# FiLM-conditioned attention and MLP, multi-head attention, and expert-choice mixture of experts

A Trainium2 kernel in raw Bass, and a series of changes to it. Each change is traced through the code, then its result is given.

The kernel writes one instruction queue per engine by hand and orders the queues only by counting semaphores. After a FiLM-conditioned attention and MLP block, `run_pairs` walks the eight head pairs of the second attention. Each pair has eight units, four batches by two heads, and the four compute engines run the same slots: 3 to 9 of pair -1 as the prologue, then 2 to 9 in a `Fori` over pairs 0 to 6 and 2 to 9 of pair 7 as the tail. In a slot TensorE writes scores, transposes and products to PSUM banks, ScalarE copies and exponentiates, VectorE reduces and normalizes, and GpSimd squares and scales the raw queries and keys. Wait thresholds are computed from the pair and the slot; routing by threshold search and eight experts follow.

## The inputs

The reference program's inputs, by name, type and shape:

~~~text
x: float32 [4, 256, 128]
cond_1024: float32 [4, 128]
L0_cond_norm1_w: float32 [128]
L0_cond_film1_w: float32 [128, 256]
L0_cond_film1_b: float32 [256]
L0_cond_q_w: float32 [128, 128]
L0_cond_q_b: float32 [128]
L0_cond_k_w: float32 [128, 128]
L0_cond_k_b: float32 [128]
L0_cond_v_w: float32 [128, 128]
L0_cond_v_b: float32 [128]
L0_cond_proj_w: float32 [128, 128]
L0_cond_proj_b: float32 [128]
L0_cond_norm2_w: float32 [128]
L0_cond_film2_w: float32 [128, 256]
L0_cond_film2_b: float32 [256]
L0_cond_mlp_w1: float32 [128, 512]
L0_cond_mlp_b1: float32 [512]
L0_cond_mlp_w2: float32 [512, 128]
L0_cond_mlp_b2: float32 [128]
L1_cond_W_ada: float32 [128, 128]
L1_cond_b_ada: float32 [128]
L1_cond_ln1_g: float32 [128]
L1_cond_ln1_b: float32 [128]
L1_cond_Wqkv: float32 [3072, 128]
L1_cond_qn_g: float32 [64]
L1_cond_qn_b: float32 [64]
L1_cond_kn_g: float32 [64]
L1_cond_kn_b: float32 [64]
L1_cond_Wout: float32 [128, 1024]
L1_cond_mlp_g: float32 [128]
L1_cond_mlp_b: float32 [128]
L1_cond_Wgate: float32 [8, 128]
L1_cond_fc1s: float32 [8, 512, 128]
L1_cond_b1s: float32 [8, 512]
L1_cond_fc2s: float32 [8, 128, 512]
L1_cond_b2s: float32 [8, 128]
~~~

## The kernel

This version passes the check below. Parts that the changes do not touch are left out, as marked.

~~~python
import concourse.bass as bass
from concourse import mybir
from contextlib import ExitStack
B, N, D = 4, 256, 128
TOK = B * N
P = 128
NT = TOK // P
TB = N // P
FF = 4 * D
FC = FF // P
H, HD = 16, 64
NP = H // 2
UP = 2 * B
E, DD = 8, 512
EC = DD // P
CAP = TOK // E
GR = P // E
VD = HD + 1
EPS0, EPS1 = 1e-6, 1e-5
SCALE0 = float(D) ** -0.5
COLS = {}
for _name, _n in (("norm1_w", 1), ("film1_b", 2), ("q_b", 1), ("k_b", 1), ("v_b", 1), ("norm2_w", 1),
                  ("film2_b", 2), ("mlp_b1", FC), ("b_ada", 1), ("ln1_g", 1), ("ln1_b", 1), ("qn_g", 1),
                  ("qn_b", 1), ("kn_g", 1), ("kn_b", 1), ("mlp_g", 1), ("mlp_b", 1), ("b1s", E * EC)):
    COLS[_name] = sum(n for _, n in COLS.values()), _n
NCOL = sum(n for _, n in COLS.values())
SHIFTS = [28] + list(range(24, -1, -4))
NR = len(SHIFTS)
CONST32 = {"ident": (0, P), "iota": (P, P), "step": (2 * P, NR)}
NCONST = 2 * P + NR
def in_range(p, dp):
    return not isinstance(p, int) or 0 <= p + dp < NP
def has_unit(p, s):
    return not isinstance(p, int) or 0 <= UP * p + s < UP * NP
def wait(eng, semaphore, value):
    if not isinstance(value, int) or value > 0:
        eng.wait_ge(semaphore, value)
def run_pairs(eng, slot_):
    for s in range(3, 2 + UP):
        slot_(-1, s)
    with eng.Fori(0, NP - 1) as p:
        for s in range(2, 2 + UP):
            slot_(p, s)
    for s in range(2, 2 + UP):
        slot_(NP - 1, s)
def conditioned_sequence_kernel(nc, x, cols, cond, film1_w, film2_w, wqkvp0, w_ada, mlp_w1, mlp_w2, rows,
                                wqkv, wout, wgate, fc1, fc2, b2s, const32, consti, constm, out):
    f32, bf16, f16, i32 = mybir.dt.float32, mybir.dt.bfloat16, mybir.dt.float16, mybir.dt.int32
    ALU, ACT, AX = mybir.AluOpType, mybir.ActivationFunctionType, mybir.AxisListType
    ds = bass.ds
    ctx = ExitStack()
    with ctx:
        def sb(name, shape, dt=f32):
            return ctx.enter_context(nc.sbuf_tensor(name, shape, dt))
        def sem(name):
            return ctx.enter_context(nc.semaphore(name))
        PS = ctx.enter_context(nc.psum_tensor("banks", [P, 8, 512], f32))
        cols_sb = sb("cols_sb", [P, NCOL])
        cond_sb = sb("cond_sb", [P, B])
        film_w = [sb("film1_sb", [P, 2 * D]), sb("film2_sb", [P, 2 * D])]
# ... lines 61 to 79 left out
        def col(name, i=0):
            o = COLS[name][0] + i
            return cols_sb[:, o:o + 1]
# ... lines 83 to 111 left out
        OH = reuse_b[:, :].bitcast(bf16).rearrange("p (t e c) -> p t e c", t=NT, e=E)
        def part(i):
            return reuse_c[:, i * TOK:(i + 1) * TOK]
        def rows_of(ap):
            return ap.rearrange("p (t d) -> p t d", d=D)
# ... lines 117 to 197 left out
        def tiles(t, b):
            return t[:, b * TB:(b + 1) * TB, :]
        block = ctx.enter_context(nc.Block())
        @block.sync
        def _(sp):
# ... lines 203 to 221 left out
            sp.wait_ge(out_st, 32)
        @block.gpsimd
        def _(pool):
            steps = [0]
            def rstd(dst, tmp, src, scale, eps, done):
                n = src.shape[1]
                nc.gpsimd.tensor_scalar(tmp, src, scale, eps, ALU.mult, ALU.add).then_inc(pool_step, 1)
                steps[0] += 1
                pool.wait_ge(pool_step, steps[0])
                nc.gpsimd.tensor_tensor(dst, tmp, mhalf[:, 0:n], ALU.pow).then_inc(done, 1)
            nc.gpsimd.memset(mhalf[:, :], -0.5).then_inc(mhalf_rdy, 1)
            nc.gpsimd.memset(vv[:, :, :, HD:VD], 1.0).then_inc(ones_rdy, 1)
            nc.gpsimd.memset(zero[:, :], 0.0).then_inc(ones_rdy, 1)
            pool.wait_ge(mhalf_rdy, 1)
            for b in range(B):
                pool.wait_ge(ss_rdy[0], b + 1)
                sl = slice(b * TB, (b + 1) * TB)
                rstd(rs[0][:, sl], var[0][:, sl], ss[0][:, sl], 1.0 / D, EPS0, rs_rdy[0])
            pool.wait_ge(l0_in, 32)
            for b in range(B):
                pool.wait_ge(x_in[b], 16)
                nc.gpsimd.tensor_tensor(tiles(xpb, b), tiles(x0, b),
                                        rows_sb[:, 0:1, :].broadcast_to([P, TB, D]), ALU.add).then_inc(xpb_rdy, 1)
            pool.wait_ge(wsum_rdy, 1)
            nc.gpsimd.tensor_tensor(wqkv_sb[:, :, 0:2, :].rearrange("p a g (h c) -> p a (g h) c", c=HD),
                                    wqkv_sb[:, :, 0:2, :].rearrange("p a g (h c) -> p a (g h) c", c=HD),
                                    wmean[:, :, :].unsqueeze(3).broadcast_to([P, NP, 4, HD]),
                                    ALU.add).then_inc(wc_rdy, 1)
            for b in range(B):
                sl = slice(b * TB, (b + 1) * TB)
                pool.wait_ge(ss_rdy[1], b + 1)
                rstd(rs[1][:, sl], var[1][:, sl], ss[1][:, sl], 1.0 / D, EPS0, rs_rdy[1])
                pool.wait_ge(x1_rdy, b + 1)
                nc.gpsimd.tensor_tensor(tiles(x1b, b), tiles(x1, b),
                                        rows_sb[:, 1:2, :].broadcast_to([P, TB, D]), ALU.add).then_inc(x1b_rdy, 1)
            for b in range(B):
                sl = slice(b * TB, (b + 1) * TB)
                pool.wait_ge(ss_rdy[2], b + 1)
                rstd(rs[2][:, sl], var[2][:, sl], mv[:, 0, sl, 1], 1.0, EPS1, rs_rdy[2])
            def slot_(p, s, late=True, early=True):
                for s0, dp, b in ((2, 0, 3), (4, 1, 0), (6, 1, 1), (8, 1, 2)):
                    if s != s0 or not in_range(p, dp):
                        continue
                    g = 4 * p + 4 * dp + b
                    pool.wait_ge(qkv_copied, 2 * g + 2)
                    raw = qk_raw[:, b * TB:(b + 1) * TB, :]
                    nc.gpsimd.tensor_tensor(qk_sq[:, :, :], raw, raw, ALU.mult).then_inc(sq_rdy, 1)
                    pool.wait_ge(var_rdy, g + 1)
                    nc.gpsimd.tensor_tensor(qk_rs[:, :], qk_var[:, :], mhalf[:, :], ALU.pow).then_inc(rs1_rdy, 1)
                    pool.wait_ge(rs1_rdy, g + 1)
                    nc.gpsimd.tensor_tensor(
                        raw.rearrange("p t (h c) -> p (t h) c", c=HD),
                        raw.rearrange("p t (h c) -> p (t h) c", c=HD),
                        qk_rs[:, :].unsqueeze(2).broadcast_to([P, 4 * TB, HD]), ALU.mult).then_inc(qkn_rdy, 1)
            run_pairs(pool, slot_)
            pool.wait_ge(ss_rdy[3], 1)
            rstd(rs[3][:, :], var[3][:, :], mv[:, 1, :, 1], 1.0, EPS1, rs_rdy[3])
            pool.wait_ge(xn3_rdy, 1)
            nc.gpsimd.tensor_copy(xh[:, 0, :, :], xn[1][:, :, :]).then_inc(xh_rdy, 1)
            pool.wait_ge(xh_rdy, 1)
            nc.gpsimd.tensor_tensor(xh[:, 1, :, :], xn[1][:, :, :], xh[:, 0, :, :],
                                    ALU.subtract).then_inc(xh_rdy, 1)
        def experts_pe(pe, mm, tr):
            pe.wait_ge(out_in, 64)
            pe.wait_ge(ot_rdy, 4 * NP)
            for t in range(NT):
                for a in range(NP):
                    last = mm(PS[:, t // 4, (t % 4) * P:(t % 4 + 1) * P], oT[:, a, t * P:(t + 1) * P],
                              wout_sb[:, a, :], start=(a == 0), stop=(a == NP - 1))
# ... lines 291 to 363 left out
                if e >= 2:
                    f = e - 2
                    pe.wait_ge(y_rdy, f + 1)
                    pe.wait_ge(oht_rdy, f + 1)
                    for t in range(NT):
                        for j in range(3):
                            last = mm(PS[:, 6 + t // 4, (t % 4) * D:(t % 4 + 1) * D],
                                      ohT[:, f % 2, t * P:(t + 1) * P], y3[:, f % 2, j, :],
                                      start=(f == 0 and t % 4 == 0 and j == 0), stop=(f == E - 1 and j == 2),
                                      skip_group_check=True)
                    last.then_inc(sc_mm, 1)
        @block.tensor
        def _(pe):
            mm, tr = nc.tensor.matmul, nc.tensor.transpose
            pe.wait_ge(film_in, 64)
            for i in range(2):
                for j in range(2):
                    o = 4 * (2 * i + j)
                    last = mm(PS[:, 7, o:o + B], film_w[i][:, j * D:(j + 1) * D], cond_sb[:, :],
                              start=True, stop=True)
            last.then_inc(film_mm, 1)
            pe.wait_ge(const_in, 32)
            def transposes(i, src, bank):
                for b in range(B):
                    pe.wait_ge(xn_rdy[i], b + 1)
                    for t in range(TB):
                        last = tr(PS[:, bank(b), t * P:(t + 1) * P], src[:, b * TB + t, :], ident)
                    last.then_inc(t_done[i], 1)
            transposes(0, xn[0], lambda b: b)
            pe.wait_ge(silu_rdy, 1)
            pe.wait_ge(film_rdy, 1)
            mm(PS[:, 7, 0:B], wada_sb[:, :], silu[:, 3, :], start=True, stop=True).then_inc(ada_mm, 1)
            pe.wait_ge(l0_in, 32)
            for b in range(B):
                pe.wait_ge(h_rdy[0], b + 1)
                if b == B - 1:
                    pe.wait_ge(film_rdy, 2)
                h = hT[0][:, b * N:(b + 1) * N]
                mm(PS[:, 4 + b, 0:N], w0[:, 0, :], h, start=True, stop=True)
                mm(PS[:, 4 + b, N:2 * N], w0[:, 1, :], h, start=True, stop=True)
                for t in range(TB):
                    last = mm(PS[:, b, t * P:(t + 1) * P], h[:, t * P:(t + 1) * P], w0[:, 2, :],
                              start=True, stop=True)
# ... lines 407 to 435 left out
            for b in range(B):
                pe.wait_ge(h_rdy[1], b + 1)
                for c in range(FC):
                    last = mm(PS[:, b + 4 * (c // 2), (c % 2) * N:(c % 2 + 1) * N], w1_sb[:, c * P:(c + 1) * P],
                              hT[1][:, b * N:(b + 1) * N], start=True, stop=True)
                    if c % 2:
                        last.then_inc(up_mm, 1)
            for b in range(B):
                pe.wait_ge(gel_rdy, b + 1)
                for t in range(TB):
                    for c in range(FC):
                        last = mm(PS[:, b, t * P:(t + 1) * P],
                                  gel[:, c, b * N + t * P:b * N + (t + 1) * P], w2_sb[:, c, :],
                                  start=(c == 0), stop=(c == FC - 1))
                last.then_inc(down_mm, 1)
            transposes(2, xn[0], lambda b: 4 + b)
            pe.wait_ge(wc_rdy, 1)
            pe.wait_ge(qkvw_in, 16)
            pe.wait_ge(h_rdy[2], B)
            def scores(p, s, b, hh):
                u = UP * p + s
                pe.wait_ge(qk_rdy, 4 * (p + s // UP) + b + 1)
                wait(pe, exp_rdy, u - 1)
                hs = slice(hh * HD, (hh + 1) * HD)
                for t in range(TB):
                    last = mm(PS[:, s % 2, t * N:(t + 1) * N], qT[hs, b, t * P:(t + 1) * P], kT[hs, b, :],
                              start=True, stop=True)
                last.then_inc(s_mm, 1)
            def make_qkv(p, t):
                g = 8 * p + t
                wait(pe, qkv_copied, g)
                h = hT[2][:, t * P:(t + 1) * P]
                pp = slice(p, p + 1) if isinstance(p, int) else ds(p, 1)
                mm(PS[:, 4, 0:2 * P], h, wqkv_sb[:, pp, 0:2, :], start=True, stop=True)
                mm(PS[:, 4, 2 * P:3 * P], h, wqkv_sb[:, pp, 2, :], start=True, stop=True).then_inc(qkv_mm, 1)
            def turn_probs(p, s):
                u = UP * p + s
                pe.wait_ge(exp_rdy, u + 1)
                wait(pe, pt_rdy, u - 1)
                for m in range(TB):
                    for t in range(TB):
                        last = tr(PS[:, 2 + s % 2, m * N + t * P:m * N + (t + 1) * P],
                                  pr[:, s % 2, t, m * P:(m + 1) * P], ident)
                last.then_inc(pt_mm, 1)
            def turn_qk(p, b):
                g = 4 * p + b
                pe.wait_ge(qkn_rdy, g + 1)
                wait(pe, qk_rdy, g)
                for i in range(2):
                    for t in range(TB):
                        last = tr(PS[:, 5, i * N + t * P:i * N + (t + 1) * P], qk_raw[:, b * TB + t, i * P:(i + 1) * P],
                                  ident)
                last.then_inc(qkt_mm, 1)
            def values(p, s):
                u, b, hh = UP * p + s, (s % UP) // 2, s % 2
                pe.wait_ge(pt_rdy, u + 1)
                wait(pe, o_rdy, u)
                for t in range(TB):
                    for m in range(TB):
                        last = mm(PS[:, 6, t * VD:(t + 1) * VD], pT[:, s % 2, m, t * P:(t + 1) * P],
                                  vv[:, b * TB + m, hh, :], start=(m == 0), stop=(m == TB - 1))
                last.then_inc(pv_mm, 1)
            def turn_out(p, b):
                g = 4 * p + b
                pe.wait_ge(o_rdy, 2 * g + 2)
                wait(pe, ot_rdy, g)
                for t in range(TB):
                    last = tr(PS[:, 7, t * P:(t + 1) * P], on[:, b * TB + t, :], ident)
                last.then_inc(ot_mm, 1)
            pe.wait_ge(ones_rdy, 2)
            def slot_(p, s):
                if has_unit(p, s + 1):
                    scores(p, s + 1, (s + 1) % UP // 2, (s + 1) % 2)
                if s >= 3 and in_range(p, 1):
                    make_qkv(p + 1, s - 3)
                if s == 2 and in_range(p, 0):
                    make_qkv(p, UP - 1)
                if has_unit(p, s):
                    turn_probs(p, s)
                for s0, dp, b in ((2, 0, 2), (4, 0, 3), (6, 1, 0), (8, 1, 1)):
                    if s == s0 and in_range(p, dp):
                        turn_qk(p + dp, b)
                if has_unit(p, s - 1):
                    values(p, s - 1)
                if s in (3, 5, 7, 9) and in_range(p, 0):
                    turn_out(p, (s - 3) // 2)
# ... lines 522 to 524 left out
        def _(act):
            av = nc.scalar.activation
            act.dma_start(cols_sb[:, :], cols).then_inc(film_in, 16)
            act.dma_start(cond_sb[:, :], cond).then_inc(film_in, 16)
            act.dma_start(film_w[0][:, :], film1_w).then_inc(film_in, 16)
            act.dma_start(film_w[1][:, :], film2_w).then_inc(film_in, 16)
            act.dma_start(c32[:, :], const32).then_inc(const_in, 16)
            act.dma_start(wada_sb[:, :], w_ada).then_inc(const_in, 16)
            act.wait_ge(film_in, 64)
            av(silu[:, 0, :], cond_sb[:, :], ACT.Exp, scale=-1.0).then_inc(silu_exp, 1)
            def turned(i, bank, scale, bias):
                for b in range(B):
                    act.wait_ge(t_done[i], b + 1)
                    av(hT[i][:, b * N:(b + 1) * N], PS[:, bank(b), 0:N], ACT.Identity, scale=scale(b),
                       bias=bias(b)).then_inc(h_rdy[i], 1)
            act.wait_ge(film_rdy, 1)
            turned(0, lambda b: b, lambda b: fA[0][:, b:b + 1], lambda b: fB[0][:, b:b + 1])
            for b in range(B):
                act.wait_ge(qkv0_mm, b + 1)
                av(qT0[:, b * N:(b + 1) * N], PS[:, 4 + b, 0:N], ACT.Identity, scale=SCALE0, bias=qbs[:, :])
                av(kT0[:, b * N:(b + 1) * N], PS[:, 4 + b, N:2 * N], ACT.Identity,
                   bias=col("k_b")).then_inc(qk0_rdy, 1)
            for b in range(B):
                act.wait_ge(nm0_rdy, b + 1)
                for t in range(TB):
                    last = av(p0[:, b, t, :], PS[:, 4 + b, t * N:(t + 1) * N], ACT.Exp, bias=nm0[:, b, t:t + 1],
                              accum_out=sum0[:, b, t:t + 1])
                last.then_inc(exp0_rdy, 1)
            for b in range(B):
                act.wait_ge(o0_mm, b + 1)
                av(oT0[:, b * N:(b + 1) * N], PS[:, 4 + b, 0:N], ACT.Identity, bias=col("v_b")).then_inc(o0_rdy, 1)
            turned(1, lambda b: 4 + b, lambda b: fA[1][:, b:b + 1], lambda b: fB[1][:, b:b + 1])
            for b in range(B):
                for c in range(FC):
                    if c % 2 == 0:
                        act.wait_ge(up_mm, 2 * b + c // 2 + 1)
                    last = av(gel[:, c, b * N:(b + 1) * N], PS[:, b + 4 * (c // 2), (c % 2) * N:(c % 2 + 1) * N],
                              ACT.Gelu, bias=col("mlp_b1", c))
                last.then_inc(gel_rdy, 1)
            act.wait_ge(film_rdy, 3)
            turned(2, lambda b: 4 + b, lambda b: col("ln1_g"), lambda b: fB[2][:, b:b + 1])
            def copy_qkv(p, t):
                g = 8 * p + t
                act.wait_ge(qkv_mm, g + 1)
                av(qk_raw[:, t, :], PS[:, 4, 0:2 * P], ACT.Copy)
                av(vv[:, t, :, 0:HD], PS[:, 4, 2 * P:3 * P].rearrange("p (h c) -> p h c", c=HD),
                   ACT.Copy).then_inc(qkv_copied, 1)
            def exps(p, s):
                u = UP * p + s
                act.wait_ge(nm_rdy, u + 1)
                wait(act, pt_mm, u - 1)
                for t in range(TB):
                    last = av(pr[:, s % 2, t, :], PS[:, s % 2, t * N:(t + 1) * N], ACT.Exp,
                              bias=nm[:, s % 2, t:t + 1])
                last.then_inc(exp_rdy, 1)
            def norm_qk(p, b):
                g = 4 * p + b
                act.wait_ge(qkt_mm, g + 1)
                av(qT[:, b, :], PS[:, 5, 0:N], ACT.Identity, scale=qg8[:, 0:1], bias=qg8[:, 1:2])
                av(kT[:, b, :], PS[:, 5, N:2 * N], ACT.Identity, scale=col("kn_g"),
                   bias=col("kn_b")).then_inc(qk_rdy, 1)
            def copy_out(p, b):
                g = 4 * p + b
                act.wait_ge(ot_mm, g + 1)
                pp = slice(p, p + 1) if isinstance(p, int) else ds(p, 1)
                av(oT[:, pp, b * N:(b + 1) * N], PS[:, 7, 0:N], ACT.Copy).then_inc(ot_rdy, 1)
            def slot_(p, s):
                if s >= 3 and in_range(p, 1):
                    copy_qkv(p + 1, s - 3)
                if s == 2 and in_range(p, 0):
                    copy_qkv(p, UP - 1)
                if has_unit(p, s + 1):
                    exps(p, s + 1)
                for s0, dp, b in ((2, 0, 2), (4, 0, 3), (6, 1, 0), (8, 1, 1)):
                    if s == s0 and in_range(p, dp):
                        norm_qk(p + dp, b)
                if s in (3, 5, 7, 9) and in_range(p, 0):
                    copy_out(p, (s - 3) // 2)
            act.wait_ge(ones_rdy, 2)
            run_pairs(act, slot_)
            for i in range(2):
                act.wait_ge(x3t_mm, i + 1)
                av(x3T[:, 512 * i:512 * (i + 1)], PS[:, 2 + i, :], ACT.Copy).then_inc(x3t_rdy, 1)
            act.wait_ge(lsub_rdy, 1)
            av(lexp[:, :, :], lsub[:, :, :], ACT.Exp).then_inc(lexp_rdy, 1)
            for i in range(2):
                act.wait_ge(gt_mm, i + 1)
                av(V[:, 512 * i:512 * (i + 1)], PS[:, 5 + i, :], ACT.Copy).then_inc(v_rdy, 1)
            act.wait_ge(nmr_rdy, 1)
            for t in range(NT):
                last = av(xn[1][:, t, :], x3[:, t, :], ACT.Identity, scale=rs[3][:, t:t + 1], bias=nmr[:, t:t + 1])
            last.then_inc(xn3_rdy, 1)
            for i in range(2):
                act.wait_ge(gath_mm, i + 1)
                av(gT[:, 4 * i:4 * i + 4, :], PS[:, i, :].rearrange("p (e c) -> p e c", c=CAP), ACT.Identity,
                   scale=col("mlp_g"), bias=col("mlp_b")).then_inc(g_rdy, 1)
            for e in range(E):
                act.wait_ge(fc1_mm, e + 1)
                if e >= 2:
                    act.wait_ge(fc2_mm, e - 1)
                for c in range(EC):
                    last = av(hid[:, e % 2, c, :], PS[:, e % 2, c * CAP:(c + 1) * CAP], ACT.Gelu_apprx_tanh,
# ... lines 627 to 629 left out
        def _(dve):
            ts, tt, stt = nc.vector.tensor_scalar, nc.vector.tensor_tensor, nc.vector.scalar_tensor_tensor
            red, cp = nc.vector.tensor_reduce, nc.vector.tensor_copy
            steps = [0]
            def link(ins):
                ins.then_inc(dve_step, 1)
                steps[0] += 1
                dve.wait_ge(dve_step, steps[0])
            def squares(i, src, b):
                for t in range(TB):
                    n = b * TB + t
                    if n >= 2 or i:
                        dve.wait_ge(dve_step, steps[0])
                    last = nc.vector.tensor_tensor_reduce(out=sq[:, t, :], in0=src[:, n, :], in1=src[:, n, :],
                                                          scale=1.0, scalar=0.0, op0=ALU.mult, op1=ALU.add,
                                                          accum_out=ss[i][:, n:n + 1])
                last.then_inc(ss_rdy[i], 1)
            def scaled(i, src, dst, b):
                dve.wait_ge(rs_rdy[i], b + 1)
                for t in range(TB):
                    n = b * TB + t
                    last = ts(dst[:, n, :], src[:, n, :], rs[i][:, n:n + 1], None, ALU.mult)
                last.then_inc(xn_rdy[i], 1)
# ... lines 653 to 659 left out
            link(nc.vector.reciprocal(silu[:, 2, :], silu[:, 1, :]))
            tt(silu[:, 3, :], cond_sb[:, :], silu[:, 2, :], ALU.mult).then_inc(silu_rdy, 1)
            ts(film1c[:, 0:1], col("film1_b", 0), 1.0, None, ALU.add)
            ts(film1c[:, 1:2], col("film2_b", 0), 1.0, None, ALU.add)
# ... lines 664 to 672 left out
            dve.wait_ge(ada_mm, 1)
            ts(fB[2][:, :], PS[:, 7, 0:B], col("b_ada"), col("ln1_b"), ALU.add, ALU.add).then_inc(film_rdy, 1)
            for b in range(B):
                dve.wait_ge(qkv0_mm, b + 1)
# ... lines 677 to 681 left out
            for b in range(B):
                dve.wait_ge(exp0_rdy, b + 1)
                link(nc.vector.reciprocal(rec0[:, b, :], sum0[:, b, :]))
                for t in range(TB):
                    last = ts(pn0[:, b, t, :], p0[:, b, t, :], rec0[:, b, t:t + 1], None, ALU.mult)
                last.then_inc(pn0_rdy, 1)
            for b in range(B):
                dve.wait_ge(pt0_mm, b + 1)
                cp(pT0[:, b, :, :], PS[:, b, :].rearrange("p (t m) -> p t m", m=N)).then_inc(pt0_rdy, 1)
            dve.wait_ge(qkvw_in, 16)
            link(red(wsum[:, :, :], wqkv_sb[:, :, 0:2, :].rearrange("p a g (h c) -> p a (g h) c", c=HD), AX.X,
                     ALU.add))
            ts(wmean[:, :, :], wsum[:, :, :], -1.0 / HD, None, ALU.mult).then_inc(wsum_rdy, 1)
            for b in range(B):
                dve.wait_ge(proj_mm, b + 1)
                dve.wait_ge(xpb_rdy, b + 1)
                tt(tiles(x1, b), PS[:, b, 0:N].rearrange("p (t d) -> p t d", d=D), tiles(xpb, b),
                   ALU.add).then_inc(x1_rdy, 1)
                dve.wait_ge(x1_rdy, b + 1)
                if b:
                    dve.wait_ge(ss_rdy[1], b)
                else:
                    dve.wait_ge(ss_rdy[0], B)
                squares(1, x1, b)
            for b in range(B):
                scaled(1, x1, xn[1], b)
            ts(qg8[:, 0:1], col("qn_g"), HD ** -0.5, None, ALU.mult)
            ts(qg8[:, 1:2], col("qn_b"), HD ** -0.5, None, ALU.mult).then_inc(film_rdy, 1)
            def row_stats(i, src, n):
                link(nc.vector.bn_stats(stats[:, i, n, :], src[:, n, :]))
                return nc.vector.bn_aggr(mv[:, i, n, :], stats[:, i, n, :])
            for b in range(B):
                dve.wait_ge(down_mm, b + 1)
                dve.wait_ge(x1b_rdy, b + 1)
                tt(tiles(x2, b), PS[:, b, 0:N].rearrange("p (t d) -> p t d", d=D), tiles(x1b, b),
                   ALU.add).then_inc(x2_rdy, 1)
                dve.wait_ge(x2_rdy, b + 1)
                for t in range(TB):
                    last = row_stats(0, x2, b * TB + t)
                last.then_inc(ss_rdy[2], 1)
            for b in range(B):
                dve.wait_ge(rs_rdy[2], b + 1)
                dve.wait_ge(t_done[0], b + 1)
                for t in range(TB):
                    n = b * TB + t
                    last = ts(xn[0][:, n, :], x2[:, n, :], mv[:, 0, n, 0:1], rs[2][:, n:n + 1], ALU.subtract,
                              ALU.mult)
                last.then_inc(xn_rdy[2], 1)
            def row_max(p, s):
                u = UP * p + s
                dve.wait_ge(s_mm, u + 1)
                wait(dve, exp_rdy, u - 1)
                red(nm[:, s % 2, :], PS[:, s % 2, :].rearrange("p (t m) -> p t m", m=N), AX.X, ALU.max,
                    negate=True).then_inc(nm_rdy, 1)
            def copy_probs(p, s):
                u = UP * p + s
                dve.wait_ge(pt_mm, u + 1)
                wait(dve, pv_mm, u - 1)
                cp(pT[:, s % 2, :, :], PS[:, 2 + s % 2, :].rearrange("p (m n) -> p m n", n=N)).then_inc(pt_rdy, 1)
            def sum_squares(p, b):
                g = 4 * p + b
                dve.wait_ge(sq_rdy, g + 1)
                red(qk_ss[:, :], qk_sq[:, :, :].rearrange("p t (h c) -> p (t h) c", c=HD), AX.X,
                    ALU.add).then_inc(qkss_rdy, 1)
                dve.wait_ge(qkss_rdy, g + 1)
                wait(dve, rs1_rdy, g)
                ts(qk_var[:, :], qk_ss[:, :], 1.0 / HD, EPS1, ALU.mult, ALU.add).then_inc(var_rdy, 1)
            def normalize(p, s):
                u, b, hh = UP * p + s, (s % UP) // 2, s % 2
                dve.wait_ge(pv_mm, u + 1)
                o = PS[:, 6, 0:TB * VD].rearrange("p (t c) -> p t c", c=VD)
                wait(dve, o_rdy, u - 1)
                nc.vector.reciprocal(rec[:, s % 2, :], o[:, :, HD]).then_inc(rec_rdy, 1)
                dve.wait_ge(rec_rdy, u + 1)
                tt(on[:, b * TB:(b + 1) * TB, hh * HD:(hh + 1) * HD], o[:, :, 0:HD],
                   rec[:, s % 2, :].unsqueeze(2).broadcast_to([P, TB, HD]), ALU.mult).then_inc(o_rdy, 1)
            def slot_(p, s):
                if has_unit(p, s + 1):
                    row_max(p, s + 1)
                for s0, dp, b in ((3, 0, 3), (5, 1, 0), (7, 1, 1), (9, 1, 2)):
                    if s == s0 and in_range(p, dp):
                        sum_squares(p + dp, b)
                if has_unit(p, s):
                    copy_probs(p, s)
                if has_unit(p, s - 1):
                    normalize(p, s - 1)
            run_pairs(dve, slot_)
            for i in range(2):
                dve.wait_ge(wo_mm, i + 1)
                tt(x3[:, 4 * i:4 * i + 4, :], PS[:, i, :].rearrange("p (t d) -> p t d", d=D),
                   x2[:, 4 * i:4 * i + 4, :], ALU.add).then_inc(x3_rdy, 1)
                dve.wait_ge(x3_rdy, i + 1)
                for t in range(4):
                    last = row_stats(1, x3, 4 * i + t)
            last.then_inc(ss_rdy[3], 1)
            dve.wait_ge(lg_mm, 1)
# ... lines 778 to 780 left out
            dve.wait_ge(lexp_rdy, 1)
            link(red(lsum[:, :], lexp[:, :, :], AX.X, ALU.add))
            link(nc.vector.reciprocal(lrec[:, :], lsum[:, :]))
            link(tt(gate[:, :, :].rearrange("p e t -> p t e"), lexp[:, :, :],
                    lrec[:, :].unsqueeze(2).broadcast_to([P, NT, E]), ALU.mult))
            cp(gx[:, :, :, :], gate[:, :, :].rearrange("p e t -> p t e").unsqueeze(3).broadcast_to([P, NT, E, GR]))\
                .then_inc(gx_rdy, 1)
# ... lines 788 to 799 left out
            dve.wait_ge(rs_rdy[3], 1)
            stt(nmr[:, :], mv[:, 1, :, 0], -1.0, rs[3][:, :], ALU.mult, ALU.mult).then_inc(nmr_rdy, 1)
            dve.wait_ge(gt_mm, 3)
            link(cp(V2[:, :], PS[:, 7, 0:P]))
# ... lines 804 to 806 left out
            with dve.Fori(0, NR) as r:
                dve.wait_ge(thr_rdy, r + 1)
                ts(ge[:, :], V[:, :], thr[:, :].bitcast(f32), None, ALU.is_ge, ALU.add,
                   accum_out=cnt[:, 0:1]).then_inc(cnt_rdy, 1)
                dve.wait_ge(cnt_rdy, r + 1)
                ts(okb[:, :], cnt[:, 0:1], float(CAP), None, ALU.is_ge).then_inc(ok_rdy, 1)
                dve.wait_ge(k_mm, r + 1)
                ts(digit[:, :], PS[:, 4, 0:1], -1.0, c32[:, ds(r + 2 * P, 1)], ALU.add, ALU.mult)\
# ... lines 815 to 821 left out
            link(ts(gt[:, :], V2[:, :], kth, None, ALU.is_gt, ALU.add, accum_out=cnt[:, 1:2]))
            ts(eq[:, :], V2[:, :], kth, None, ALU.is_equal, ALU.add, accum_out=cnt[:, 2:3]).then_inc(tie_rdy, 1)
            dve.wait_ge(tie_rdy, 1)
            nc.vector.tensor_tensor_scan(scan1[:, :], eq[:, :], zero[:, :], 0.0, ALU.add, ALU.add)
            dve.wait_ge(tie_mm, 1)
            link(ts(need[:, :], PS[:, 5, 0:1], -1.0, float(CAP), ALU.mult, ALU.add))
            link(stt(sel[:, :], scan1[:, :], need[:, :], eq[:, :], ALU.is_le, ALU.mult))
            stt(mask[:, :], gt[:, :], 0.0, sel[:, :], ALU.add, ALU.add, accum_out=cnt[:, 3:4]).then_inc(off_rdy, 1)
            dve.wait_ge(off_rdy, 1)
            link(nc.vector.tensor_tensor_scan(scan2[:, :], mask[:, :], zero[:, :], 0.0, ALU.add, ALU.add))
            dve.wait_ge(off_mm, 1)
            stt(slot[:, :], scan2[:, :], PS[:, 6, 0:1], mask[:, :], ALU.add, ALU.mult).then_inc(slot_rdy, 1)
            dve.wait_ge(slot_mm, 1)
            link(cp(slotT[:, :, :, :], PS[:, 7, 0:P].rearrange("p (e t j) -> p e t j", t=NT, j=2)))
# ... lines 836 to 840 left out
            dve.wait_ge(w_mm, 1)
            red(wsel[:, :], PS[:, 4, 0:3 * E].rearrange("p (e j) -> p e j", j=3), AX.X, ALU.add).then_inc(w_rdy, 1)
            dve.wait_ge(w_rdy, 1)
            dve.wait_ge(fc_in, 48)
            for e in range(E + 1):
# ... lines 846 to 850 left out
                if e >= 1:
# ... lines 852 to 856 left out
                    if f >= 2:
                        dve.wait_ge(sc_mm, f - 1)
                    tt(y, PS[:, 4 + f % 2, 0:D], b2_sb[:, f, :], ALU.add).then_inc(ysum_rdy, 1)
                    dve.wait_ge(ysum_rdy, f + 1)
                    link(ts(z, y, wsel[:, f:f + 1], None, ALU.mult))
# ... lines 862 to 867 left out
            for i in range(2):
                tt(y_out[:, 4 * i:4 * i + 4, :], PS[:, 6 + i, :].rearrange("p (t d) -> p t d", d=D),
                   x3[:, 4 * i:4 * i + 4, :], ALU.add).then_inc(out_rdy, 1)
def kernel(**inputs):
    import numpy as np
# ... lines 873 to 879 left out
    for n in ("qn_g", "qn_b", "kn_g", "kn_b"):
        columns[n] = np.tile(g1(n), 2)
# ... lines 882 to 904 left out
    args = [nc.dram_tensor(k, v.shape, mybir.dt.from_np(v.dtype), kind="ExternalInput").ap()
            for k, v in arrays.items()]
    args.append(nc.dram_tensor("out_0", (TOK, D), mybir.dt.float32, kind="ExternalOutput").ap())
# ... lines 908 to 911 left out
~~~

## The check

Each version is built for the chip and then run in the instruction-level simulator with its race detector on. The run must end, and the outputs must be finite and agree with the reference within bounds. A version can fail by a data race (a PSUM bank conflict among them), a semaphore race, a deadlock, NaN or inf, wrong values, a read of memory that it has not written, or a refusal by the build. The simulator fills memory that was never written with NaN and refuses most reads of bytes that still belong to an earlier tile.

## Change 1, to the kernel above

~~~diff
--- before.py
+++ after.py
@@ -264,8 +264,12 @@
                         continue
                     g = 4 * p + 4 * dp + b
                     pool.wait_ge(qkv_copied, 2 * g + 2)
+                    wait(pool, qkss_rdy, g)
                     raw = qk_raw[:, b * TB:(b + 1) * TB, :]
                     nc.gpsimd.tensor_tensor(qk_sq[:, :, :], raw, raw, ALU.mult).then_inc(sq_rdy, 1)
+                    pool.wait_ge(qkss_rdy, g + 1)
+                    nc.gpsimd.tensor_scalar(qk_var[:, :], qk_ss[:, :], 1.0 / HD, EPS1, ALU.mult,
+                                            ALU.add).then_inc(var_rdy, 1)
                     pool.wait_ge(var_rdy, g + 1)
                     nc.gpsimd.tensor_tensor(qk_rs[:, :], qk_var[:, :], mhalf[:, :], ALU.pow).then_inc(rs1_rdy, 1)
                     pool.wait_ge(rs1_rdy, g + 1)
@@ -382,7 +386,7 @@
                     last = mm(PS[:, 7, o:o + B], film_w[i][:, j * D:(j + 1) * D], cond_sb[:, :],
                               start=True, stop=True)
             last.then_inc(film_mm, 1)
-            pe.wait_ge(const_in, 32)
+            pe.wait_ge(const_in, 16)
             def transposes(i, src, bank):
                 for b in range(B):
                     pe.wait_ge(xn_rdy[i], b + 1)
@@ -454,7 +458,7 @@
             pe.wait_ge(h_rdy[2], B)
             def scores(p, s, b, hh):
                 u = UP * p + s
-                pe.wait_ge(qk_rdy, 4 * (p + s // UP) + b + 1)
+                pe.wait_ge(qk_rdy, 4 * ((UP * p + s - s % UP) // UP if isinstance(p, int) else p + s // UP) + b + 1)
                 wait(pe, exp_rdy, u - 1)
                 hs = slice(hh * HD, (hh + 1) * HD)
                 for t in range(TB):
@@ -566,6 +570,8 @@
             def copy_qkv(p, t):
                 g = 8 * p + t
                 act.wait_ge(qkv_mm, g + 1)
+                wait(act, qkt_mm, 4 * p + t // 2 - 3)
+                wait(act, pv_mm, 8 * p + 2 * (t // 2) - 6)
                 av(qk_raw[:, t, :], PS[:, 4, 0:2 * P], ACT.Copy)
                 av(vv[:, t, :, 0:HD], PS[:, 4, 2 * P:3 * P].rearrange("p (h c) -> p h c", c=HD),
                    ACT.Copy).then_inc(qkv_copied, 1)
@@ -580,6 +586,7 @@
             def norm_qk(p, b):
                 g = 4 * p + b
                 act.wait_ge(qkt_mm, g + 1)
+                wait(act, s_mm, 2 * g - 6)
                 av(qT[:, b, :], PS[:, 5, 0:N], ACT.Identity, scale=qg8[:, 0:1], bias=qg8[:, 1:2])
                 av(kT[:, b, :], PS[:, 5, N:2 * N], ACT.Identity, scale=col("kn_g"),
                    bias=col("kn_b")).then_inc(qk_rdy, 1)
@@ -741,11 +748,9 @@
             def sum_squares(p, b):
                 g = 4 * p + b
                 dve.wait_ge(sq_rdy, g + 1)
+                wait(dve, var_rdy, g)
                 red(qk_ss[:, :], qk_sq[:, :, :].rearrange("p t (h c) -> p (t h) c", c=HD), AX.X,
                     ALU.add).then_inc(qkss_rdy, 1)
-                dve.wait_ge(qkss_rdy, g + 1)
-                wait(dve, rs1_rdy, g)
-                ts(qk_var[:, :], qk_ss[:, :], 1.0 / HD, EPS1, ALU.mult, ALU.add).then_inc(var_rdy, 1)
             def normalize(p, s):
                 u, b, hh = UP * p + s, (s % UP) // 2, s % 2
                 dve.wait_ge(pv_mm, u + 1)
@@ -753,6 +758,7 @@
                 wait(dve, o_rdy, u - 1)
                 nc.vector.reciprocal(rec[:, s % 2, :], o[:, :, HD]).then_inc(rec_rdy, 1)
                 dve.wait_ge(rec_rdy, u + 1)
+                wait(dve, ot_mm, 4 * p + s // 2 - 3)
                 tt(on[:, b * TB:(b + 1) * TB, hh * HD:(hh + 1) * HD], o[:, :, 0:HD],
                    rec[:, s % 2, :].unsqueeze(2).broadcast_to([P, TB, HD]), ALU.mult).then_inc(o_rdy, 1)
             def slot_(p, s):
~~~

The change moves the `qk_var` computation from `sum_squares` to the GpSimd queue, lowers the TensorE wait on `const_in` from 32 to 16, rewrites the `qk_rdy` threshold in `scores`, and adds waits before buffer reuse. Two things are to be checked: whether the `qkss_rdy` and `var_rdy` waits order every reuse of `qk_ss`, and whether `const_in` at 16 guarantees that the `c32` load has landed before `transposes` reads `ident`.

For each batch step `g`, `red` in `sum_squares` writes `qk_ss` and raises `qkss_rdy` to `g + 1`. GpSimd reads it in the new `tensor_scalar`, behind `pool.wait_ge(qkss_rdy, g + 1)`, and that instruction raises `var_rdy` to `g + 1`. The following `red` stands behind `wait(dve, var_rdy, g)` with its own `g`, so it overwrites `qk_ss` only after the previous read has completed. The first place holds.

`const_in` gets 16 from the load of `c32` and 16 from the load of `wada_sb`. ScalarE issues the two with no wait between them, and `CONST32` puts `ident` in the first 128 columns of the constants. The Trainium skill's page "DMA: Bandwidth & Descriptors" says that a DMA's engines count separately and that completion is not in issue order.

The engine completions of the `wada_sb` load can therefore fill part of the 16 while `c32` is still outstanding. `pe.wait_ge(const_in, 16)` passes on that count, and `tr` in `transposes(0, ...)` reads an `ident` that has not landed. The threshold does not identify the load that met it, which is a semaphore race, and a chip would suffer from it too.

Verdict: it fails with a semaphore race.

Result: the version failed with a semaphore race.

~~~text
SemaphoreRace: PE (I-268) waits for semaphore $110 const_in >= 16, which can be met by Activation (I-1513) (incremented it to 16) and also by Activation (I-1514) (incremented it to 32): on hardware the wait may pass after either.
~~~

## Change 2, to the kernel above

~~~diff
--- before.py
+++ after.py
@@ -264,8 +264,12 @@
                         continue
                     g = 4 * p + 4 * dp + b
                     pool.wait_ge(qkv_copied, 2 * g + 2)
+                    wait(pool, qkss_rdy, g)
                     raw = qk_raw[:, b * TB:(b + 1) * TB, :]
                     nc.gpsimd.tensor_tensor(qk_sq[:, :, :], raw, raw, ALU.mult).then_inc(sq_rdy, 1)
+                    pool.wait_ge(qkss_rdy, g + 1)
+                    nc.gpsimd.tensor_scalar(qk_var[:, :], qk_ss[:, :], 1.0 / HD, EPS1, ALU.mult,
+                                            ALU.add).then_inc(var_rdy, 1)
                     pool.wait_ge(var_rdy, g + 1)
                     nc.gpsimd.tensor_tensor(qk_rs[:, :], qk_var[:, :], mhalf[:, :], ALU.pow).then_inc(rs1_rdy, 1)
                     pool.wait_ge(rs1_rdy, g + 1)
@@ -454,7 +458,7 @@
             pe.wait_ge(h_rdy[2], B)
             def scores(p, s, b, hh):
                 u = UP * p + s
-                pe.wait_ge(qk_rdy, 4 * (p + s // UP) + b + 1)
+                pe.wait_ge(qk_rdy, 4 * ((UP * p + s - s % UP) // UP if isinstance(p, int) else p + s // UP) + b + 1)
                 wait(pe, exp_rdy, u - 1)
                 hs = slice(hh * HD, (hh + 1) * HD)
                 for t in range(TB):
@@ -741,11 +745,9 @@
             def sum_squares(p, b):
                 g = 4 * p + b
                 dve.wait_ge(sq_rdy, g + 1)
+                wait(dve, var_rdy, g)
                 red(qk_ss[:, :], qk_sq[:, :, :].rearrange("p t (h c) -> p (t h) c", c=HD), AX.X,
                     ALU.add).then_inc(qkss_rdy, 1)
-                dve.wait_ge(qkss_rdy, g + 1)
-                wait(dve, rs1_rdy, g)
-                ts(qk_var[:, :], qk_ss[:, :], 1.0 / HD, EPS1, ALU.mult, ALU.add).then_inc(var_rdy, 1)
             def normalize(p, s):
                 u, b, hh = UP * p + s, (s % UP) // 2, s % 2
                 dve.wait_ge(pv_mm, u + 1)
~~~

The change computes `qk_var` on the GpSimd queue instead of in `sum_squares`, with new waits on `qkss_rdy` and `var_rdy`, and rewrites the `qk_rdy` threshold in `scores`. Two things are to be checked: whether the `qkss_rdy` and `var_rdy` waits order each write and read of `qk_sq`, `qk_ss` and `qk_var` without a cyclic wait, and whether the new threshold still covers the `norm_qk` that `scores` reads.

In batch step `g`, GpSimd writes `qk_sq` and raises `sq_rdy` to `g + 1`. `red` waits for that, writes `qk_ss` and raises `qkss_rdy`. The new `tensor_scalar` waits for that, writes `qk_var` and raises `var_rdy`, for which the `pow` waits. For reuse, `wait(pool, qkss_rdy, g)` guards `qk_sq`, `wait(dve, var_rdy, g)` guards `qk_ss`, and the previous step's wait on `rs1_rdy` covers the `pow` that read `qk_var`.

Both engines visit `g` = 0 to 31 in order, GpSimd at slots 2, 4, 6, 8 and VectorE one slot later. Each of these waits needs an increment of step `g - 1`, or one earlier in the chain of step `g`; at `g` = 0 `wait` emits nothing for 0. No circle closes.

With integer `p`, `UP * p + s - s % UP` equals 8 × (`p` + `s // 8`), so the quotient is `p + s // UP`, the register branch's value. Pair -1 passes `s` = 8, 9, 10 and asks for 1, 1, 2; pair 7 ends at 32. `norm_qk` raises `qk_rdy` once per `4 * p + b`, so each threshold names the pair and batch that `scores` reads.

Verdict: it passes the check.

Result: the version passed the check.

## Change 3, on top of change 2

~~~diff
--- before.py
+++ after.py
@@ -264,12 +264,8 @@
                         continue
                     g = 4 * p + 4 * dp + b
                     pool.wait_ge(qkv_copied, 2 * g + 2)
-                    wait(pool, qkss_rdy, g)
                     raw = qk_raw[:, b * TB:(b + 1) * TB, :]
                     nc.gpsimd.tensor_tensor(qk_sq[:, :, :], raw, raw, ALU.mult).then_inc(sq_rdy, 1)
-                    pool.wait_ge(qkss_rdy, g + 1)
-                    nc.gpsimd.tensor_scalar(qk_var[:, :], qk_ss[:, :], 1.0 / HD, EPS1, ALU.mult,
-                                            ALU.add).then_inc(var_rdy, 1)
                     pool.wait_ge(var_rdy, g + 1)
                     nc.gpsimd.tensor_tensor(qk_rs[:, :], qk_var[:, :], mhalf[:, :], ALU.pow).then_inc(rs1_rdy, 1)
                     pool.wait_ge(rs1_rdy, g + 1)
@@ -386,7 +382,7 @@
                     last = mm(PS[:, 7, o:o + B], film_w[i][:, j * D:(j + 1) * D], cond_sb[:, :],
                               start=True, stop=True)
             last.then_inc(film_mm, 1)
-            pe.wait_ge(const_in, 32)
+            pe.wait_ge(const_in, 16)
             def transposes(i, src, bank):
                 for b in range(B):
                     pe.wait_ge(xn_rdy[i], b + 1)
@@ -570,6 +566,8 @@
             def copy_qkv(p, t):
                 g = 8 * p + t
                 act.wait_ge(qkv_mm, g + 1)
+                wait(act, qkt_mm, 4 * p + t // 2 - 3)
+                wait(act, pv_mm, 8 * p + 2 * (t // 2) - 6)
                 av(qk_raw[:, t, :], PS[:, 4, 0:2 * P], ACT.Copy)
                 av(vv[:, t, :, 0:HD], PS[:, 4, 2 * P:3 * P].rearrange("p (h c) -> p h c", c=HD),
                    ACT.Copy).then_inc(qkv_copied, 1)
@@ -584,6 +582,7 @@
             def norm_qk(p, b):
                 g = 4 * p + b
                 act.wait_ge(qkt_mm, g + 1)
+                wait(act, s_mm, 2 * g - 6)
                 av(qT[:, b, :], PS[:, 5, 0:N], ACT.Identity, scale=qg8[:, 0:1], bias=qg8[:, 1:2])
                 av(kT[:, b, :], PS[:, 5, N:2 * N], ACT.Identity, scale=col("kn_g"),
                    bias=col("kn_b")).then_inc(qk_rdy, 1)
@@ -755,6 +754,7 @@
                 wait(dve, o_rdy, u - 1)
                 nc.vector.reciprocal(rec[:, s % 2, :], o[:, :, HD]).then_inc(rec_rdy, 1)
                 dve.wait_ge(rec_rdy, u + 1)
+                wait(dve, ot_mm, 4 * p + s // 2 - 3)
                 tt(on[:, b * TB:(b + 1) * TB, hh * HD:(hh + 1) * HD], o[:, :, 0:HD],
                    rec[:, s % 2, :].unsqueeze(2).broadcast_to([P, TB, HD]), ALU.mult).then_inc(o_rdy, 1)
             def slot_(p, s):
~~~

The change removes the `qk_var` computation and both `qkss_rdy` waits from the GpSimd queue, lowers the TensorE wait on `const_in` to 16, and adds waits before buffer reuse in `copy_qkv`, `norm_qk` and `normalize`. Two things are to be checked: whether `const_in` at 16 guarantees that `c32` has landed before `ident` is read, and whether some engine writes `qk_var` and increments `var_rdy` for every `g`.

ScalarE issues the loads of `c32` and `wada_sb` one after the other without a wait, and each adds 16 to `const_in`. `CONST32` puts `ident` in the first 128 columns of the constants. The Trainium skill's page "DMA: Bandwidth & Descriptors" warns that, for two DMAs in flight on one semaphore, the later one's engine completions can fill the count that was meant for the earlier. With part of the 16 from `wada_sb` and `c32` still outstanding, `pe.wait_ge(const_in, 16)` passes and `tr` in `transposes(0, ...)` reads an `ident` that has not landed. This is a semaphore race.

In the version it starts from, GpSimd's `tensor_scalar` wrote `qk_var` and raised `var_rdy`. The diff deletes it, while `sum_squares` ends at `red`, which raises only `qkss_rdy`. At `g` = 0 GpSimd stops at `pool.wait_ge(var_rdy, g + 1)` with 0 of 1, `qkn_rdy` stays 0, and `turn_qk` holds TensorE.

That second fault, a deadlock, comes later. GpSimd reaches `g` = 0 only after `qkv_copied` is 2, so after `make_qkv`, which TensorE issues behind its `const_in` wait. The race is met first.

Verdict: it fails with a semaphore race.

Result: the version failed with a semaphore race.

~~~text
SemaphoreRace: PE (I-245) waits for semaphore $110 const_in >= 16, which can be met by Activation (I-1490) (incremented it to 16) and also by Activation (I-1491) (incremented it to 32): on hardware the wait may pass after either.
~~~
